# Expert stages: how the Pool engine prepares each scatter of finished expert rows

A Trainium2 kernel in raw Bass, reviewed for correctness before it was run.

## The reference

~~~python
import numpy as np
import jax
import jax.numpy as jnp
def _softmax(x, axis=-1):
    return jax.nn.softmax(x, axis=axis)
def _gelu(x):
    return jax.nn.gelu(x, approximate=True)
def _silu(x):
    return jax.nn.silu(x)
def _sigmoid(x):
    return jax.nn.sigmoid(x)
def _layernorm(x, axis=-1, eps=1e-05):
    m = jnp.mean(x, axis=axis, keepdims=True)
    v = jnp.var(x, axis=axis, keepdims=True)
    return (x - m) / jnp.sqrt(v + eps)
def _scatter_add(tgt, idx, src, axis=0):
    return tgt.at[idx].add(src)
def _segment_sum(src, seg, n):
    return jax.ops.segment_sum(src, seg, n)
kernel_name = 'mk_xattn_ffn_d2_seqx_r4_f485ff'
def setup_inputs(seed: int=0):
    np.random.seed(seed)
    _w = jnp.asarray
    def _rec_inputs():
        import jax
        import jax.numpy as jnp
        _rk = jax.random.key(seed)
        x = -0.0002928 + 1 * jax.random.normal(jax.random.fold_in(_rk, 1), (2, 1024, 256), jnp.float32)
        _lenS = 1024 - jax.random.randint(jax.random.fold_in(_rk, 7), (2,), 0, max(1, 1024 // 4) + 1, jnp.int32)
        _lenS2 = 154 - jax.random.randint(jax.random.fold_in(_rk, 8), (2,), 0, max(1, 154 // 4) + 1, jnp.int32)
        _ctx_1024P = jax.random.normal(jax.random.fold_in(_rk, 11), (2, 16, 256), jnp.float32)
        _ctx_1024c = jax.random.dirichlet(jax.random.fold_in(_rk, 511), 0.3 * jnp.ones((16,), jnp.float32), (2, 154))
        _ctx_1024t = jnp.einsum('bsk,bkd->bsd', _ctx_1024c, _ctx_1024P)
        _ctx_1024t = _ctx_1024t * jax.lax.rsqrt(jnp.mean(jnp.square(_ctx_1024t)) + 1e-12) * 0.953939
        ctx_1024 = -1.39393e-06 + 0.999914 * (_ctx_1024t + 0.3 * jax.random.normal(jax.random.fold_in(_rk, 611), (2, 154, 256), jnp.float32))
        return (x, ctx_1024)
    x, ctx_1024 = _rec_inputs()
    def _L0_xattn_setup():
        import jax, jax.numpy as jnp
        import numpy as np
        EMBED = 256
        HEADS = 16
        HEAD_DIM = EMBED // HEADS
        key = jax.random.key(seed)
        ks = jax.random.split(key, 11)
        B, S = (2, 512)
        scale = 1.0 / np.sqrt(EMBED)
        inp = {'Q': jax.random.normal(ks[0], (B, S, EMBED), jnp.float32), 'K': jax.random.normal(ks[1], (B, S, EMBED), jnp.float32), 'V': jax.random.normal(ks[2], (B, S, EMBED), jnp.float32), 'Wq': jax.random.normal(ks[3], (EMBED, EMBED), jnp.float32) * scale, 'bq': jnp.zeros((EMBED,), jnp.float32), 'Wk': jax.random.normal(ks[4], (EMBED, EMBED), jnp.float32) * scale, 'bk': jnp.zeros((EMBED,), jnp.float32), 'Wv': jax.random.normal(ks[5], (EMBED, EMBED), jnp.float32) * scale, 'bv': jnp.zeros((EMBED,), jnp.float32), 'Wo': jax.random.normal(ks[6], (EMBED, EMBED), jnp.float32) * scale, 'bo': jnp.zeros((EMBED,), jnp.float32)}
        return inp
    _L0_xattn_all = _L0_xattn_setup()
    _L0_xattn_in = {k: v for k, v in _L0_xattn_all.items() if k in ('Wq', 'bq', 'Wk', 'bk', 'Wv', 'bv', 'Wo', 'bo')}
    del _L0_xattn_all
    def _L0_ffn_setup():
        import jax, jax.numpy as jnp
        import numpy as np
        B, S, H, F, E = (4, 512, 256, 1024, 8)
        key = jax.random.key(seed)
        ks = jax.random.split(key, 8)
        s = 1.0 / np.sqrt(H)
        sf = 1.0 / np.sqrt(F)
        return {'x': jax.random.normal(ks[0], (B, S, H), jnp.float32), 'wr': jax.random.uniform(ks[1], (H, E), jnp.float32, -s, s), 'br': jax.random.uniform(ks[2], (E,), jnp.float32, -s, s), 'w1': jax.random.uniform(ks[3], (E, H, F), jnp.float32, -s, s), 'b1': jax.random.uniform(ks[4], (E, F), jnp.float32, -s, s), 'w2': jax.random.uniform(ks[5], (E, F, H), jnp.float32, -sf, sf), 'b2': jax.random.uniform(ks[6], (E, H), jnp.float32, -sf, sf)}
    _L0_ffn_all = _L0_ffn_setup()
    _L0_ffn_in = {k: v for k, v in _L0_ffn_all.items() if k in ('wr', 'br', 'w1', 'b1', 'w2', 'b2')}
    del _L0_ffn_all
    def _L1_xattn_setup():
        import jax, jax.numpy as jnp
        import numpy as np
        DIM = 256
        HEADS = 16
        DIM_HEAD = 64
        INNER = HEADS * DIM_HEAD
        MLP = 1024
        EPS = 1e-05
        def _layernorm(x, g, b):
            mu = jnp.mean(x, axis=-1, keepdims=True)
            var = jnp.mean(jnp.square(x - mu), axis=-1, keepdims=True)
            return (x - mu) * jax.lax.rsqrt(var + EPS) * g + b
        def _l2norm(x):
            n = jnp.sqrt(jnp.sum(jnp.square(x), axis=-1, keepdims=True))
            return x / jnp.maximum(n, 1e-12)
        def _split_heads(x, B, N):
            return x.reshape(B, N, HEADS, DIM_HEAD).transpose(0, 2, 1, 3)
        key = jax.random.key(seed)
        ks = jax.random.split(key, 16)
        B, N = (4, 512)
        s = 0.02
        return {'Q': jax.random.normal(ks[0], (B, N, DIM), jnp.float32), 'K': jax.random.normal(ks[1], (B, N, DIM), jnp.float32), 'V': jax.random.normal(ks[2], (B, N, DIM), jnp.float32), 'wq': jax.random.normal(ks[3], (DIM, INNER), jnp.float32) * s, 'wk': jax.random.normal(ks[4], (DIM, INNER), jnp.float32) * s, 'wv': jax.random.normal(ks[5], (DIM, INNER), jnp.float32) * s, 'wo': jax.random.normal(ks[6], (INNER, DIM), jnp.float32) * s, 'bo': jnp.zeros((DIM,), jnp.float32), 'w1': jax.random.normal(ks[7], (DIM, MLP), jnp.float32) * s, 'b1': jnp.zeros((MLP,), jnp.float32), 'w2': jax.random.normal(ks[8], (MLP, DIM), jnp.float32) * s, 'b2': jnp.zeros((DIM,), jnp.float32), 'ln1_g': jnp.ones((DIM,), jnp.float32), 'ln1_b': jnp.zeros((DIM,), jnp.float32), 'ln2_g': jnp.ones((DIM,), jnp.float32), 'ln2_b': jnp.zeros((DIM,), jnp.float32)}
    _L1_xattn_all = _L1_xattn_setup()
    _L1_xattn_in = {k: v for k, v in _L1_xattn_all.items() if k in ('wq', 'wk', 'wv', 'wo', 'bo', 'w1', 'b1', 'w2', 'b2', 'ln1_g', 'ln1_b', 'ln2_g', 'ln2_b')}
    del _L1_xattn_all
    def _L1_ffn_setup():
        import math
        import jax, jax.numpy as jnp
        import numpy as np
        B, S, H = (4, 1024, 256)
        FFN = 1024
        E = 16
        N_ZERO, N_COPY, N_CONST = (1, 1, 2)
        MLP_START = N_ZERO + N_COPY + N_CONST
        E_MLP = E - MLP_START
        TOP_K = 2
        CAP_FACTOR = 1.0
        EPS = 1e-05
        def _rmsnorm(x, w, eps):
            return x * jax.lax.rsqrt(jnp.mean(x * x, axis=-1, keepdims=True) + eps) * w
        key = jax.random.key(seed)
        ks = jax.random.split(key, 6)
        std = jnp.float32(0.02)
        return {'x': jax.random.normal(ks[0], (B, S, H), jnp.float32), 'norm_weight': jnp.ones((H,), jnp.float32), 'router_weight': jax.random.normal(ks[1], (E, H), jnp.float32) * std, 'router_bias': jnp.zeros((E,), jnp.float32), 'fc1_weight': jax.random.normal(ks[2], (E_MLP, FFN, H), jnp.float32) * std, 'fc1_bias': jnp.zeros((E_MLP, FFN), jnp.float32), 'fc2_weight': jax.random.normal(ks[3], (E_MLP, H, FFN), jnp.float32) * std, 'fc2_bias': jnp.zeros((E_MLP, H), jnp.float32), 'constant_vectors': jax.random.normal(ks[4], (N_CONST, H), jnp.float32) * std}
    _L1_ffn_all = _L1_ffn_setup()
    _L1_ffn_in = {k: v for k, v in _L1_ffn_all.items() if k in ('norm_weight', 'router_weight', 'router_bias', 'fc1_weight', 'fc1_bias', 'fc2_weight', 'fc2_bias', 'constant_vectors')}
    del _L1_ffn_all
    return {'x': x, 'ctx_1024': ctx_1024, 'L0_xattn_Wq': _L0_xattn_in['Wq'], 'L0_xattn_bq': _L0_xattn_in['bq'], 'L0_xattn_Wk': _L0_xattn_in['Wk'], 'L0_xattn_bk': _L0_xattn_in['bk'], 'L0_xattn_Wv': _L0_xattn_in['Wv'], 'L0_xattn_bv': _L0_xattn_in['bv'], 'L0_xattn_Wo': _L0_xattn_in['Wo'], 'L0_xattn_bo': _L0_xattn_in['bo'], 'L0_ffn_wr': _L0_ffn_in['wr'], 'L0_ffn_br': _L0_ffn_in['br'], 'L0_ffn_w1': _L0_ffn_in['w1'], 'L0_ffn_b1': _L0_ffn_in['b1'], 'L0_ffn_w2': _L0_ffn_in['w2'], 'L0_ffn_b2': _L0_ffn_in['b2'], 'L1_xattn_wq': _L1_xattn_in['wq'], 'L1_xattn_wk': _L1_xattn_in['wk'], 'L1_xattn_wv': _L1_xattn_in['wv'], 'L1_xattn_wo': _L1_xattn_in['wo'], 'L1_xattn_bo': _L1_xattn_in['bo'], 'L1_xattn_w1': _L1_xattn_in['w1'], 'L1_xattn_b1': _L1_xattn_in['b1'], 'L1_xattn_w2': _L1_xattn_in['w2'], 'L1_xattn_b2': _L1_xattn_in['b2'], 'L1_xattn_ln1_g': _L1_xattn_in['ln1_g'], 'L1_xattn_ln1_b': _L1_xattn_in['ln1_b'], 'L1_xattn_ln2_g': _L1_xattn_in['ln2_g'], 'L1_xattn_ln2_b': _L1_xattn_in['ln2_b'], 'L1_ffn_norm_weight': _L1_ffn_in['norm_weight'], 'L1_ffn_router_weight': _L1_ffn_in['router_weight'], 'L1_ffn_router_bias': _L1_ffn_in['router_bias'], 'L1_ffn_fc1_weight': _L1_ffn_in['fc1_weight'], 'L1_ffn_fc1_bias': _L1_ffn_in['fc1_bias'], 'L1_ffn_fc2_weight': _L1_ffn_in['fc2_weight'], 'L1_ffn_fc2_bias': _L1_ffn_in['fc2_bias'], 'L1_ffn_constant_vectors': _L1_ffn_in['constant_vectors']}
def reference(x, ctx_1024, L0_xattn_Wq, L0_xattn_bq, L0_xattn_Wk, L0_xattn_bk, L0_xattn_Wv, L0_xattn_bv, L0_xattn_Wo, L0_xattn_bo, L0_ffn_wr, L0_ffn_br, L0_ffn_w1, L0_ffn_b1, L0_ffn_w2, L0_ffn_b2, L1_xattn_wq, L1_xattn_wk, L1_xattn_wv, L1_xattn_wo, L1_xattn_bo, L1_xattn_w1, L1_xattn_b1, L1_xattn_w2, L1_xattn_b2, L1_xattn_ln1_g, L1_xattn_ln1_b, L1_xattn_ln2_g, L1_xattn_ln2_b, L1_ffn_norm_weight, L1_ffn_router_weight, L1_ffn_router_bias, L1_ffn_fc1_weight, L1_ffn_fc1_bias, L1_ffn_fc2_weight, L1_ffn_fc2_bias, L1_ffn_constant_vectors):
    import jax
    import jax.numpy as jnp
    def _L0_xattn_ref(Q, K, V, Wq, bq, Wk, bk, Wv, bv, Wo, bo):
        import jax, jax.numpy as jnp
        import numpy as np
        EMBED = 256
        HEADS = 16
        HEAD_DIM = EMBED // HEADS
        B, Sq, _ = Q.shape
        Sk = K.shape[1]
        q = Q @ Wq + bq
        k = K @ Wk + bk
        v = V @ Wv + bv
        q = q.reshape(B, Sq, HEADS, HEAD_DIM).transpose(0, 2, 1, 3)
        k = k.reshape(B, Sk, HEADS, HEAD_DIM).transpose(0, 2, 1, 3)
        v = v.reshape(B, Sk, HEADS, HEAD_DIM).transpose(0, 2, 1, 3)
        scores = jnp.einsum('bhqd,bhkd->bhqk', q, k) / jnp.sqrt(jnp.float32(HEAD_DIM))
        attn = jax.nn.softmax(scores, axis=-1)
        out = jnp.einsum('bhqk,bhkd->bhqd', attn, v)
        out = out.transpose(0, 2, 1, 3).reshape(B, Sq, EMBED)
        return out @ Wo + bo
    def _L0_ffn_ref(x, wr, br, w1, b1, w2, b2):
        import jax, jax.numpy as jnp
        import numpy as np
        B, S, H, F, E = (4, 512, 256, 1024, 8)
        scores = jnp.einsum('bsh,he->bse', x, wr) + br
        expert_id = jnp.argmax(scores, axis=-1)
        h = jnp.einsum('bsh,ehf->ebsf', x, w1) + b1[:, None, None, :]
        h = jax.nn.gelu(h, approximate=False)
        y = jnp.einsum('ebsf,efh->ebsh', h, w2) + b2[:, None, None, :]
        one_hot = jax.nn.one_hot(expert_id, E, dtype=x.dtype)
        out = jnp.einsum('ebsh,bse->bsh', y, one_hot)
        return out
    def _L1_xattn_ref(Q, K, V, wq, wk, wv, wo, bo, w1, b1, w2, b2, ln1_g, ln1_b, ln2_g, ln2_b):
        import jax, jax.numpy as jnp
        import numpy as np
        DIM = 256
        HEADS = 16
        DIM_HEAD = 64
        INNER = HEADS * DIM_HEAD
        MLP = 1024
        EPS = 1e-05
        def _layernorm(x, g, b):
            mu = jnp.mean(x, axis=-1, keepdims=True)
            var = jnp.mean(jnp.square(x - mu), axis=-1, keepdims=True)
            return (x - mu) * jax.lax.rsqrt(var + EPS) * g + b
        def _l2norm(x):
            n = jnp.sqrt(jnp.sum(jnp.square(x), axis=-1, keepdims=True))
            return x / jnp.maximum(n, 1e-12)
        def _split_heads(x, B, N):
            return x.reshape(B, N, HEADS, DIM_HEAD).transpose(0, 2, 1, 3)
        B, Nq, _ = Q.shape
        Nk = K.shape[1]
        Qn = _layernorm(Q, ln1_g, ln1_b)
        Kn = _layernorm(K, ln1_g, ln1_b)
        Vn = _layernorm(V, ln1_g, ln1_b)
        q = _split_heads(Qn @ wq, B, Nq)
        k = _split_heads(Kn @ wk, B, Nk)
        v = _split_heads(Vn @ wv, B, Nk)
        qn = _l2norm(q)
        kn = _l2norm(k)
        attn = jnp.einsum('bhqd,bhkd->bhqk', qn, kn)
        out = jnp.einsum('bhqk,bhkd->bhqd', attn, v)
        out = out.transpose(0, 2, 1, 3).reshape(B, Nq, INNER)
        x = Q + out @ wo + bo
        xn = _layernorm(x, ln2_g, ln2_b)
        h = jax.nn.gelu(xn @ w1 + b1, approximate=False)
        return x + h @ w2 + b2
    def _L1_ffn_ref(x, norm_weight, router_weight, router_bias, fc1_weight, fc1_bias, fc2_weight, fc2_bias, constant_vectors):
        import math
        import jax, jax.numpy as jnp
        import numpy as np
        B, S, H = (4, 1024, 256)
        FFN = 1024
        E = 16
        N_ZERO, N_COPY, N_CONST = (1, 1, 2)
        MLP_START = N_ZERO + N_COPY + N_CONST
        E_MLP = E - MLP_START
        TOP_K = 2
        CAP_FACTOR = 1.0
        EPS = 1e-05
        def _rmsnorm(x, w, eps):
            return x * jax.lax.rsqrt(jnp.mean(x * x, axis=-1, keepdims=True) + eps) * w
        Bsz, Sl, Hd = x.shape
        N = Bsz * Sl
        CAP = int(math.ceil(CAP_FACTOR * N * TOP_K / E))
        x_flat = x.reshape(N, Hd)
        xn = _rmsnorm(x_flat, norm_weight, EPS)
        logits = xn @ router_weight.T + router_bias
        probs = jax.nn.softmax(logits, axis=-1)
        gate_vals, expert_idx = jax.lax.top_k(probs, TOP_K)
        e_flat = expert_idx.reshape(-1)
        g_flat = gate_vals.reshape(-1)
        oh = jax.nn.one_hot(e_flat, E, dtype=jnp.int32)
        pos = jnp.sum(jnp.cumsum(oh, axis=0) * oh, axis=-1) - 1
        keep = pos < CAP
        slot = jnp.clip(pos, 0, CAP - 1)
        tok = jnp.repeat(jnp.arange(N), TOP_K)
        contrib = xn[tok] * keep[:, None].astype(x.dtype)
        dispatch = jnp.zeros((E, CAP, Hd), x.dtype).at[e_flat, slot].add(contrib)
        out_zero = jnp.zeros((N_ZERO, CAP, Hd), x.dtype)
        out_copy = dispatch[N_ZERO:N_ZERO + N_COPY]
        out_const = jnp.broadcast_to(constant_vectors[:, None, :], (N_CONST, CAP, Hd))
        dm = dispatch[MLP_START:]
        h = jnp.einsum('ech,efh->ecf', dm, fc1_weight) + fc1_bias[:, None, :]
        h = jax.nn.gelu(h, approximate=False)
        out_mlp = jnp.einsum('ecf,ehf->ech', h, fc2_weight) + fc2_bias[:, None, :]
        expert_out = jnp.concatenate([out_zero, out_copy, out_const, out_mlp], axis=0)
        gathered = expert_out[e_flat, slot]
        w = g_flat * keep.astype(g_flat.dtype)
        combined = (gathered * w[:, None]).reshape(N, TOP_K, Hd).sum(axis=1)
        gate_sums = w.reshape(N, TOP_K).sum(axis=1, keepdims=True)
        out = combined / jnp.where(gate_sums > 0, gate_sums, 1.0)
        return out.reshape(Bsz, Sl, Hd)
    x = x + _L0_xattn_ref(_layernorm(x, axis=-1), ctx_1024, ctx_1024, L0_xattn_Wq, L0_xattn_bq, L0_xattn_Wk, L0_xattn_bk, L0_xattn_Wv, L0_xattn_bv, L0_xattn_Wo, L0_xattn_bo)
    x = x + _L0_ffn_ref(_layernorm(x, axis=-1), L0_ffn_wr, L0_ffn_br, L0_ffn_w1, L0_ffn_b1, L0_ffn_w2, L0_ffn_b2)
    x = x + _L1_xattn_ref(_layernorm(x, axis=-1), ctx_1024, ctx_1024, L1_xattn_wq, L1_xattn_wk, L1_xattn_wv, L1_xattn_wo, L1_xattn_bo, L1_xattn_w1, L1_xattn_b1, L1_xattn_w2, L1_xattn_b2, L1_xattn_ln1_g, L1_xattn_ln1_b, L1_xattn_ln2_g, L1_xattn_ln2_b)
    x = x + _L1_ffn_ref(_layernorm(x, axis=-1), L1_ffn_norm_weight, L1_ffn_router_weight, L1_ffn_router_bias, L1_ffn_fc1_weight, L1_ffn_fc1_bias, L1_ffn_fc2_weight, L1_ffn_fc2_bias, L1_ffn_constant_vectors)
    return x
_drawn_inputs = setup_inputs
def setup_inputs(seed=0):
    import zlib
    import numpy as np
    out = dict(_drawn_inputs(seed))
    spreads = {'L0_xattn_bq': (0.0, 0.1),
     'L0_xattn_bk': (0.0, 2.0),
     'L0_xattn_bv': (0.0, 0.1),
     'L0_xattn_bo': (0.0, 0.1),
     'L1_xattn_bo': (0.0, 0.1),
     'L1_xattn_b1': (0.0, 0.413),
     'L1_xattn_b2': (0.0, 0.1),
     'L1_xattn_ln1_g': (1.0, 0.2),
     'L1_xattn_ln1_b': (0.0, 0.1),
     'L1_xattn_ln2_g': (1.0, 0.6),
     'L1_xattn_ln2_b': (0.0, 0.8),
     'L1_ffn_norm_weight': (1.0, 0.2),
     'L1_ffn_router_bias': (0.0, 0.1),
     'L1_ffn_fc1_bias': (0.0, 0.8),
     'L1_ffn_fc2_bias': (0.0, 0.301)}
    factors = {'L0_ffn_b1': 3.868, 'L0_ffn_b2': 2.894, 'L1_ffn_constant_vectors': 25.168}
    for name, (base, spread) in spreads.items():
        noise = np.random.default_rng([zlib.crc32(name.encode()), seed]).standard_normal(out[name].shape)
        drawn = base * np.exp(spread * noise) if base else spread * noise
        out[name] = jnp.asarray(drawn.astype(out[name].dtype))
    for name, factor in factors.items():
        out[name] = (out[name] * factor).astype(out[name].dtype)
    return out
~~~

## The kernel before

This version passed the check below.

Parts that the change does not touch are left out, as marked.

~~~python
import math
from contextlib import ExitStack
import concourse.bass as bass
from concourse import mybir
F32 = mybir.dt.float32
I32 = mybir.dt.int32
U32 = mybir.dt.uint32
ACT = mybir.ActivationFunctionType
ALU = mybir.AluOpType
X_AXIS = mybir.AxisListType.X
P = 128
D = 256
KC = D // P
BATCH, SEQ, CTX = 2, 1024, 154
N = BATCH * SEQ
TILES = N // P
TPB = SEQ // P
CTX_SPLIT = ((0, P), (P, CTX - P))
EPS = 1e-5
H0, HD0 = 16, 16
HALF_HEADS = P // HD0
HALVES = H0 // HALF_HEADS
GROUP = 4
GROUPS = H0 // GROUP
GW = GROUP * CTX
ROWS = HALF_HEADS * CTX
CHUNKS = -(-ROWS // P)
PADDED = CHUNKS * P
FILLS = ((0, 4), (4, 4), (8, CHUNKS - 8))
NF = len(FILLS)
VW = HD0 + 1
PAIR0 = [min(P * c // CTX, HALF_HEADS - 2) for c in range(CHUNKS)]
E0, F = 8, 1024
FC = F // P
# ... lines 35 to 37 left out
INNER = H1 * HD1
IC = INNER // P
E1, PLAIN = 16, 4
MLPS = E1 - PLAIN
CAP = N * 2 // E1
ROWS1 = MLPS * CAP
ZM = 4
SLOT_STORES = -(-ROWS0 // (ZM * P)) + -(-ROWS1 // (ZM * P))
SKIP = 1 << 20
ROUTER_BANKS = (0, 1, 7)
SMALL = (
# ... lines 49 to 57 left out
BROADCAST = {"bo0", "bo1", "mb2", "br0", "br1", "nw", "cv", "bv0", "order0", "order1", "thresh0",
             "before0", "tile_no", "base1"}
PLAIN_WIDTH = sum(math.prod(s[1:]) for n, s in SMALL if n not in BROADCAST)
SPREAD_WIDTH = sum(math.prod(s[1:]) for n, s in SMALL if n in BROADCAST)
# ... lines 62 to 75 left out
class Core:
# ... lines 77 to 79 left out
    def stage_semaphore(self, name):
        self.count += 1
        sem = self.nc.alloc_semaphore(name=f"{name}_{self.count}")
# ... lines 83 to 114 left out
def inverse_roots(k, pool, sums, powers):
    pool.wait_ge(sums, 1)
    k.nc.gpsimd.tensor_tensor(k.rstd[:, :], k.rstd[:, :], k.half_neg[:, 0:TILES],
                              ALU.pow).then_inc(powers, 1)
def context_stage(k):
    nc = k.nc
    with ExitStack() as own_memory:
        def sb(name, shape, dt=F32):
            return own_memory.enter_context(nc.sbuf_tensor(name, shape, dt))
        def sem(name):
            return k.stage_semaphore(name)
        ctxT = sb("ctxT", [P, KC, BATCH, CTX])
        C = sb("C", [P, BATCH, 2, D])
# ... lines 128 to 144 left out
        with nc.Block() as block:
            @block.sync
            def _(sp):
# ... lines 148 to 177 left out
                for rows, buffer in ((ROWS0, k.slots0), (ROWS1, k.slots1)):
                    for a in range(0, rows, ZM * P):
                        m = min(ZM, (rows - a) // P)
                        sp.dma_start(buffer[a:a + m * P, :].rearrange("(p m) d -> p m d", m=m),
                                     k.zeros[:, 0:m, :]).then_inc(k.zeroed, 16)
                sp.wait_ge(k.w0_in, 32)
            @block.scalar
            def _(act):
                act.dma_start(k.plain_pack[:, :], k.ap["plain_pack"]).then_inc(plain_in, 16)
                act.dma_start(k.spread_pack[:, :],
                              k.ap["spread_pack"].to_broadcast((P, SPREAD_WIDTH))).then_inc(spread_in, 16)
            @block.gpsimd
            def _(pool):
                nc.gpsimd.memset(v0_rows[:, :, :, CHUNKS - 1, :], 0.0).then_inc(cleared, 1)
                nc.gpsimd.memset(k.zeros[:, :, 0:D], 0.0).then_inc(cleared, 1)
                nc.gpsimd.memset(k.zeros[:, :, D:D + 1], float(SKIP)).then_inc(cleared, 1)
                pool.wait_ge(consts_set, 2)
                inverse_roots(k, pool, x_sums, x_roots)
                pool.wait_ge(ctx_sums, 1)
                nc.gpsimd.tensor_tensor(crs[:, :, :], crs[:, :, :],
                                        k.half_neg[:, 0:4].rearrange("p (b j) -> p b j", b=2),
                                        ALU.pow).then_inc(ctx_roots, 1)
                pool.wait_ge(spread_in, 16)
                for q in range(4):
                    pool.wait_ge(x_kept, q + 1)
                    x = k.X[:, q * TILES // 4:(q + 1) * TILES // 4, :]
                    nc.gpsimd.tensor_tensor(x, x, wide(k.small["bo0"], (P, TILES // 4, D), 1),
                                            ALU.add).then_inc(xb, 1)
                pool.wait_ge(xb, 4)
# ... lines 207 to 303 left out
def attention0_stage(k):
    nc = k.nc
    k.stage_begins()
    with ExitStack() as own_memory:
        def sb(name, shape, dt=F32):
            return own_memory.enter_context(nc.sbuf_tensor(name, shape, dt))
        def sem(name):
            return k.stage_semaphore(name)
# ... lines 312 to 316 left out
        O = sb("O", [P, H0, HD0])
# ... lines 318 to 332 left out
        BANK_T, BANK_V, BANK_M = 4, 6, 7
        M = k.PS[:, BANK_M, :]
        def group_bank(g):
            return 2 * (g % 2)
        with nc.Block() as block:
            @block.tensor
            def _(pe):
# ... lines 340 to 429 left out
                project_o(TILES - 1)
            @block.gpsimd
            def _(pool):
                def stage_in(t):
                    at_least(pool, x_turned, t)
                    nc.gpsimd.tensor_copy(xin[:, :], k.XN[:, t, :]).then_inc(x_in_ready, 1)
                k.clear_spent()
                stage_in(0)
# ... lines 438 to 441 left out
                def raise_scores(t, h):
                    for g in (2 * h, 2 * h + 1):
                        act.wait_ge(shifted, 4 * t + g + 1)
                        part = k.probs[:, h, (g % 2) * GW:(g % 2 + 1) * GW]
                        nc.scalar.activation(part, part, ACT.Exp, scale=HD0 ** -0.5).then_inc(raised, 1)
                def keep_turned(t, h):
                    at_least(act, summed, 2 * t + h - 1)
                    for f, (c0, m) in enumerate(FILLS):
                        act.wait_ge(turned, 2 * NF * t + NF * h + f + 1)
                        nc.scalar.activation(
                            pT[:, h, c0:c0 + m, :],
                            k.PS[:, BANK_T + (NF * h + f) % 2, 0:m * P].rearrange("p (c q) -> p c q", c=m),
                            ACT.Copy).then_inc(turned_kept, 1)
                def keep_o(t):
                    act.wait_ge(o_turned, t + 1)
                    nc.scalar.activation(oT[:, :, :], M[:, 0:D].rearrange("p (c q) -> p c q", c=KC),
                                         ACT.Copy).then_inc(oT_ready, 1)
                def tile(t, before):
                    if before:
                        keep_turned(t - 1, 1)
                    raise_scores(t, 0)
                    keep_turned(t, 0)
                    if before:
                        keep_o(t - 1)
                    raise_scores(t, 1)
                tile(0, False)
                tile(1, True)
                with act.Fori(2, TILES) as t:
                    tile(t, True)
                keep_turned(TILES - 1, 1)
                keep_o(TILES - 1)
            @block.vector
            def _(dve):
                own = Own(dve, dve_own)
                def shift(t, g):
                    h = g // 2
                    scores = k.PS[:, group_bank(g):group_bank(g) + 2, 0:2 * CTX].rearrange(
                        "p q (h k) -> p q h k", h=2)
                    top = peak[:, g, :].rearrange("p (q h) -> p q h", q=2)
                    dve.wait_ge(scored, 4 * t + g + 1)
                    own.then(nc.vector.tensor_reduce(top, scores, X_AXIS, ALU.max))
                    at_least(dve, turned, 2 * NF * (t - 1) + NF * (h + 1))
                    for q in range(2):
                        a = (g % 2) * GW + q * 2 * CTX
                        last = nc.vector.tensor_tensor(
                            k.probs[:, h, a:a + 2 * CTX].rearrange("p (h k) -> p h k", h=2),
                            scores[:, q, :, :],
                            peak[:, g, 2 * q:2 * q + 2].rearrange("p (h a) -> p h a", a=1)
                            .to_broadcast((P, 2, CTX)), ALU.subtract)
                    last.then_inc(shifted, 1)
                def keep_x(t):
                    dve.wait_ge(x_turned, t + 1)
                    nc.vector.tensor_copy(xT[:, :, :], M[:, 0:D].rearrange("p (c q) -> p c q", c=KC))\
                        .then_inc(xT_ready, 1)
                def keep_q(t):
                    dve.wait_ge(q_made, t + 1)
                    for h in range(HALVES):
                        last = nc.vector.tensor_scalar(qT[:, h, :], M[:, h * P:(h + 1) * P],
                                                       k.small["bq0"][:, h:h + 1], None, ALU.add)
                    last.then_inc(qT_ready, 1)
                def divide(t, h):
                    out = k.PS[:, BANK_V, 0:HALF_HEADS * VW].rearrange("p (h v) -> p h v", v=VW)
                    part = inv[:, h * HALF_HEADS:(h + 1) * HALF_HEADS].rearrange("p (h a) -> p h a", a=1)
                    dve.wait_ge(summed, 2 * t + h + 1)
                    own.then(nc.vector.reciprocal(part, out[:, :, HD0:VW]))
                    at_least(dve, o_turned, t)
                    nc.vector.tensor_tensor(O[:, h * HALF_HEADS:(h + 1) * HALF_HEADS, :], out[:, :, 0:HD0],
                                            part.to_broadcast((P, HALF_HEADS, HD0)),
                                            ALU.mult).then_inc(divided, 1)
                def add_x(t):
                    dve.wait_ge(o_made, t + 1)
                    nc.vector.tensor_tensor(k.X[:, t, :], M[:, 0:D], k.X[:, t, :], ALU.add)\
                        .then_inc(x_added, 1)
                    dve.wait_ge(x_added, t + 1)
                    nc.vector.bn_stats(k.stats[:, t, :], k.X[:, t, :])
                def tile(t, before, after):
                    shift(t, 0)
                    shift(t, 1)
                    if after:
                        keep_x(t + 1)
                    if before:
                        divide(t - 1, 1)
                    shift(t, 2)
                    shift(t, 3)
                    if after:
                        keep_q(t + 1)
                    divide(t, 0)
                    if before:
                        add_x(t - 1)
                keep_x(0)
                keep_q(0)
                tile(0, False, True)
                tile(1, True, True)
                with dve.Fori(2, TILES - 1) as t:
                    own.enter(t, 2, GROUPS + HALVES)
                    tile(t, True, True)
                own.leave(TILES - 3)
                tile(TILES - 1, True, False)
                divide(TILES - 1, 1)
                add_x(TILES - 1)
def experts_stage(k, layer, count, blocks, slots, made, expert_of):
    nc = k.nc
    w1, w2, b1, b2 = (k.ap[f"{layer}{w}"] for w in ("w1", "w2", "b1", "b2"))
    W = blocks * P
    HB = W * FC // 512
    CPB = FC // HB
    BANK_X, BANK_Y = 4, 5
    with ExitStack() as own_memory:
        def sb(name, shape, dt=F32):
            return own_memory.enter_context(nc.sbuf_tensor(f"{layer}_{name}", shape, dt))
        def sem(name):
            return k.stage_semaphore(f"{layer}_{name}")
        rows = sb("rows", [P, 2, blocks, D + 1])
        numbers = sb("numbers", [P, count, blocks])
        to = sb("to", [P, 2, blocks], U32)
        xT = sb("rowsT", [P, 2, KC, W])
        hT = sb("hT", [P, 2, FC, W])
        w1_sb = sb("w1_sb", [P, 2, KC, F])
        w2_sb = sb("w2_sb", [P, 2, FC, D])
        b1_sb = sb("b1_sb", [P, 2, FC])
        b2_sb = sb("b2_sb", [P, 2, D])
        y = sb("y", [P, 2, blocks, D])
        rows_in = [sem(f"rows_in{r}") for r in range(2)]
        w1_in = [sem(f"w1_in{r}") for r in range(2)]
        w2_in = [sem(f"w2_in{r}") for r in range(2)]
        b1_in = [sem(f"b1_in{r}") for r in range(2)]
        b2_in = [sem(f"b2_in{r}") for r in range(2)]
        stored = [sem(f"stored{r}") for r in range(2)]
        turned, xT_ready = sem("rows_turned"), sem("rowsT_ready")
        upped = sem("upped")
        bent = sem("bent")
        downed, y_ready, numbered = sem("downed"), sem("y_ready"), sem("numbered")
        def after(i, back=0):
            j, r = i
            return 2 * j + r + 1 - back
        def pairs(eng, one):
            one((0, 0), True, False)
            one((0, 1), False, False)
            one((1, 0), False, False)
            with eng.Fori(1, count // 2 - 1) as j:
                one((j, 1), False, False)
                one((j + 1, 0), False, False)
            one((count // 2 - 1, 1), False, True)
        def before(i):
            j, r = i
            return (j, 0) if r else (j - 1, 1)
        def behind(i):
            j, r = i
            return (j + 1, 0) if r else (j, 1)
        def load_second(eng, i):
            j, r = i
            e = expert_of(eng, 2 * j + r)
            eng.dma_start(b2_sb[:, r, :], b2[bass.ds(e, 1), :].to_broadcast((P, D))).then_inc(b2_in[r], 16)
            eng.dma_start(w2_sb[:, r, :, :], w2[bass.ds(e, 1), :, :, :]
                          .rearrange("a p c d -> p (a c) d")).then_inc(w2_in[r], 16)
        with nc.Block() as block:
            @block.sync
            def _(sp):
                def load(i):
                    j, r = i
                    tile = 2 * j + r
                    e = expert_of(sp, tile)
                    at_least(sp, numbered, after(i, 2))
                    sp.dma_start(rows[:, r, :, :],
                                 slots.rearrange("(i n p) d -> i p n d", p=P, n=blocks)[bass.ds(tile, 1), :, :, :]
                                 .rearrange("a p n d -> p (a n) d")).then_inc(rows_in[r], 16)
                    at_least(sp, upped, HB * after(i, 2))
                    sp.dma_start(w1_sb[:, r, :, :], w1[bass.ds(e, 1), :, :, :]
                                 .rearrange("a p c f -> p (a c) f")).then_inc(w1_in[r], 16)
                    at_least(sp, bent, HB * after(i, 2))
                    sp.dma_start(b1_sb[:, r, :], b1[bass.ds(e, 1), :, :].rearrange("a p f -> p (a f)"))\
                        .then_inc(b1_in[r], 16)
                load((0, 0))
                load_second(sp, (0, 0))
                load((0, 1))
                load_second(sp, (0, 1))
                with sp.Fori(1, count // 2) as j:
                    load((j, 0))
                    load((j, 1))
            @block.tensor
            def _(pe):
                def turn(i):
                    j, r = i
                    pe.wait_ge(rows_in[r], 16 * (j + 1))
                    at_least(pe, xT_ready, after(i, 1))
                    for n in range(blocks):
                        for c in range(KC):
                            last = nc.tensor.transpose(k.PS[:, BANK_X, c * W + n * P:c * W + (n + 1) * P],
                                                       rows[:, r, n, c * P:(c + 1) * P], k.ident)
                    last.then_inc(turned, 1)
                def up(i, first):
                    j, r = i
                    pe.wait_ge(w1_in[r], 16 * (j + 1))
                    pe.wait_ge(xT_ready, after(i))
                    for q in range(HB):
                        if not first:
                            at_least(pe, bent, HB * after(i, 2) + q + 1)
                        for f in range(q * CPB, (q + 1) * CPB):
                            for c in range(KC):
                                last = nc.tensor.matmul(
                                    k.PS[:, q, (f - q * CPB) * W:(f - q * CPB + 1) * W],
                                    w1_sb[:, r, c, f * P:(f + 1) * P], xT[:, r, c, :],
                                    start=c == 0, stop=c == KC - 1)
                        last.then_inc(upped, 1)
                def down(i):
                    j, r = i
                    pe.wait_ge(w2_in[r], 16 * (j + 1))
                    pe.wait_ge(bent, HB * after(i))
                    at_least(pe, y_ready, after(i, 2))
                    for n in range(blocks):
                        for f in range(FC):
                            last = nc.tensor.matmul(k.PS[:, BANK_Y + r, n * D:(n + 1) * D],
                                                    hT[:, r, f, n * P:(n + 1) * P], w2_sb[:, r, f, :],
                                                    start=f == 0, stop=f == FC - 1)
                    last.then_inc(downed, 1)
                def tile(i, first, last):
                    up(i, first)
                    if not last:
                        turn(behind(i))
                    if not first:
                        down(before(i))
                turn((0, 0))
                pairs(pe, tile)
                down((count // 2 - 1, 1))
            @block.scalar
            def _(act):
                def bend(i):
                    j, r = i
                    act.wait_ge(b1_in[r], 16 * (j + 1))
                    at_least(act, downed, after(i, 2))
                    for q in range(HB):
                        act.wait_ge(upped, HB * after(i, 1) + q + 1)
                        for f in range(q * CPB, (q + 1) * CPB):
                            last = nc.scalar.activation(
                                hT[:, r, f, :], k.PS[:, q, (f - q * CPB) * W:(f - q * CPB + 1) * W],
                                ACT.Gelu, bias=b1_sb[:, r, f:f + 1])
                        last.then_inc(bent, 1)
                def tile(i, first, last):
                    bend(i)
                    if not first and not last:
                        act.wait_ge(y_ready, after(before(i)))
                        load_second(act, behind(i))
                pairs(act, tile)
            @block.gpsimd
            def _(pool):
                def store(i):
                    pool.wait_ge(y_ready, after(i))
                    pool.wait_ge(k.zeroed, 16)
                    for n in range(blocks):
                        nc.gpsimd.indirect_dma_start(
                            out=made, out_offset=bass.IndirectOffsetOnAxis(ap=to[:, i[1], n:n + 1], axis=0),
                            in_=y[:, i[1], n, :], in_offset=None, bounds_check=made.shape[0] - 1,
                            oob_is_err=False).then_inc(stored[i[1]], 16)
                pairs(pool, lambda i, first, last: store(i))
                for r in range(2):
                    pool.wait_ge(stored[r], 16 * blocks * (count // 2))
            @block.vector
            def _(dve):
                def keep_x(i):
                    j, r = i
                    dve.wait_ge(turned, after(i))
                    at_least(dve, upped, HB * after(i, 2))
                    nc.vector.tensor_copy(xT[:, r, :, :],
                                          k.PS[:, BANK_X, 0:KC * W].rearrange("p (c w) -> p c w", c=KC))\
                        .then_inc(xT_ready, 1)
                    nc.vector.tensor_copy(numbers[:, bass.ds(2 * j + r, 1), :],
                                          rows[:, r:r + 1, :, D]).then_inc(numbered, 1)
                def keep_y(i):
                    j, r = i
                    dve.wait_ge(b2_in[r], 16 * (j + 1))
                    dve.wait_ge(downed, after(i))
                    at_least(dve, stored[r], 16 * blocks * j)
                    dve.wait_ge(numbered, after(i))
                    nc.vector.tensor_copy(to[:, r:r + 1, :], numbers[:, bass.ds(2 * j + r, 1), :])
                    nc.vector.tensor_tensor(
                        y[:, r, :, :], k.PS[:, BANK_Y + r, 0:blocks * D].rearrange("p (n d) -> p n d", n=blocks),
                        b2_sb[:, r:r + 1, :].to_broadcast((P, blocks, D)), ALU.add).then_inc(y_ready, 1)
                def tile(i, first, last):
                    if not last:
                        keep_x(behind(i))
                    if not first:
                        keep_y(before(i))
                keep_x((0, 0))
                pairs(dve, tile)
                keep_y((count // 2 - 1, 1))
def router_tensor(k, pe, experts, weights, xn_ready, turned, hT, hT_ready, scored):
    nc = k.nc
    for t in range(TILES + 2):
        if t < TILES:
            pe.wait_ge(xn_ready, t + 1)
            at_least(pe, hT_ready, t - 2)
            for c in range(KC):
                last = nc.tensor.transpose(k.PS[:, ROUTER_BANKS[t % 3], c * P:(c + 1) * P],
                                           k.XN[:, t, c * P:(c + 1) * P], k.ident)
            last.then_inc(turned, 1)
        if t > 1:
            pe.wait_ge(hT_ready, t - 1)
            for c in range(KC):
                last = nc.tensor.matmul(k.PS[:, 2, (t - 2) * experts:(t - 1) * experts], hT[:, (t - 2) % 3, c, :],
                                        weights[:, c, :], start=c == 0, stop=c == KC - 1)
            last.then_inc(scored, 1)
def router_scalar(k, act, turned, hT, hT_ready, scored):
    for t in range(TILES):
        act.wait_ge(turned, t + 1)
        at_least(act, scored, t - 2)
        k.nc.scalar.activation(hT[:, t % 3, :, :],
                               k.PS[:, ROUTER_BANKS[t % 3], 0:D].rearrange("p (c q) -> p c q", c=KC),
                               ACT.Copy).then_inc(hT_ready, 1)
def running_sum(k, own, source, odd, even):
    nc = k.nc
    for step, to in ((1, odd), (2, even), (4, odd), (8, even)):
        nc.vector.tensor_copy(to[:, 0:step, :], source[:, 0:step, :])
        own.then(nc.vector.tensor_tensor(to[:, step:TILES, :], source[:, step:TILES, :],
                                         source[:, 0:TILES - step, :], ALU.add))
        source = to
def first_of_largest(k, own, one_hot, scores, top, order, experts):
    nc = k.nc
    shape = (P, TILES, experts)
    own.then(nc.vector.tensor_reduce(top, scores, X_AXIS, ALU.max))
    own.then(nc.vector.tensor_tensor(one_hot, scores, wide(top, shape, 2), ALU.is_equal))
    own.then(nc.vector.tensor_tensor(one_hot, one_hot, wide(order, shape, 1), ALU.mult))
    own.then(nc.vector.tensor_reduce(top, one_hot, X_AXIS, ALU.max))
    own.then(nc.vector.tensor_tensor(one_hot, one_hot, wide(top, shape, 2), ALU.is_equal))
def route0_stage(k):
    nc = k.nc
    with ExitStack() as own_memory:
        def sb(name, shape, dt=F32):
            return own_memory.enter_context(nc.sbuf_tensor(name, shape, dt))
        def sem(name):
            return k.stage_semaphore(name)
        hT = sb("hT0", [P, 3, KC, P])
        logits = sb("logits", [P, TILES, E0])
        one_hot = sb("one_hot", [P, TILES, E0])
        upto, part_sum = sb("upto", [P, TILES + 1, E0]), sb("part_sum", [P, TILES, E0])
        place = sb("place", [P, TILES, E0])
        top = sb("top", [P, TILES])
        grid = sb("grid", [P, E0, TILES])
        tiles_of = sb("tiles_of", [P, E0])
        start = sb("start", [P, E0])
        square = sb("square", [P, E0, E0])
        over = sb("over", [P, SLOT_TILES0, E0])
        expert = sb("expert", [P, SLOT_TILES0])
        slot = sb("slot", [P, TILES])
        dve_own, sums, powers = sem("dve_own"), sem("sums"), sem("powers")
        xn_ready, turned, hT_ready, scored = sem("xn_ready"), sem("turned"), sem("hT_ready"), sem("scored")
        chosen, ranked, slots_ready, scattered = sem("chosen"), sem("ranked"), sem("slots_ready"), sem("scattered")
        kn = sb("kn", [P, BATCH, 2, INNER])
        vn = sb("vn", [P, BATCH, 2, INNER])
        sq = sb("sq", [P, INNER])
        kvT = sb("kvT", [P, 2, P])
        ss = sb("ss", [P, BATCH, 2, H1])
        k_made, v_made, sq_made, v_taken = sem("k_made"), sem("v_made"), sem("sq_made"), sem("v_taken")
        k_copied, k_sums, k_roots, kn_ready = sem("k_copied"), sem("k_sums"), sem("k_roots"), sem("kn_ready")
        kvT_made, kvT_ready, m_made, m_taken = sem("kvT_made"), sem("kvT_ready"), sem("m_made"), sem("m_taken")
        BANK_K, BANK_V = 3, 5
        BANK_R = 2
        RANKS, COUNTS = TILES * E0, 2 * TILES * E0
        PAIR_BANKS, M_BANKS = (0, 1), (7, 3)
        with nc.Block() as block:
            @block.tensor
            def _(pe):
                def keys(n):
                    project(n, k.wk1, BANK_K, k_copied, k_made)
# ... lines 805 to 851 left out
            def _(act):
# ... lines 853 to 870 left out
                for n in range(BATCH * IC):
                    b, i = divmod(n, IC)
                    act.wait_ge(m_made, n + 1)
                    nc.scalar.activation(k.keyval1[:, b, i, :], k.PS[:, M_BANKS[n % 2], 0:D],
                                         ACT.Copy).then_inc(m_taken, 1)
            @block.gpsimd
            def _(pool):
                def root_keys(n):
                    b, j = divmod(n, 2)
                    rows = CTX_SPLIT[j][1]
                    pool.wait_ge(k_sums, n + 1)
                    nc.gpsimd.tensor_tensor(ss[0:rows, b, j, :], ss[0:rows, b, j, :],
                                            k.half_pos[0:rows, 0:H1], ALU.pow).then_inc(k_roots, 1)
                inverse_roots(k, pool, sums, powers)
                root_keys(0)
                root_keys(1)
                pool.wait_ge(k.zeroed, 16 * SLOT_STORES)
                pool.wait_ge(slots_ready, 1)
                for t in range(TILES):
                    nc.gpsimd.indirect_dma_start(
                        out=k.slots0, out_offset=bass.IndirectOffsetOnAxis(ap=k.slot0[:, t:t + 1], axis=0),
                        in_=k.rows_out[:, t, :], in_offset=None).then_inc(scattered, 16)
# ... lines 893 to 970 left out
def attention1_stage(k):
    nc = k.nc
    k.stage_begins()
    with ExitStack() as own_memory:
        def sb(name, shape, dt=F32):
            return own_memory.enter_context(nc.sbuf_tensor(name, shape, dt))
        def sem(name):
            return k.stage_semaphore(name)
# ... lines 979 to 1005 left out
        x1_summed, x1_rooted, xh1_ready, xh1_turned, xh1T_ready = (sem(n) for n in (
            "x1_summed", "x1_rooted", "xh1_ready", "xh1_turned", "xh1T_ready"))
        upped, bent, downed, x_ready, xn_free = (sem(n) for n in (
            "upped", "bent", "downed", "x_ready", "xn_free"))
        BANK_Q, BANK_QT, BANK_H, BANK_Y, BANK_T = 0, 2, 4, 6, 7
        with nc.Block() as block:
            @block.sync
            def _(sp):
# ... lines 1014 to 1020 left out
                for a in range(0, 2 * N, ZM * P):
                    sp.dma_start(k.made1[a:a + ZM * P, :].rearrange("(p m) d -> p m d", m=ZM),
                                 k.zeros[:, :, 0:D]).then_inc(k.zeroed, 16)
                sp.wait_ge(w_in, 48)
            def turns(eng, one):
# ... lines 1026 to 1037 left out
            def _(pe):
# ... lines 1039 to 1087 left out
                def g(t, last_x1):
                    pe.wait_ge(bent, 2 * t + 2)
                    pe.wait_ge(x1_ready, last_x1)
                    for f in range(FC):
                        last = nc.tensor.matmul(k.PS[:, BANK_Y, 0:D], hT[:, f, :], w2[:, f, :],
                                                start=f == 0, stop=f == FC - 1)
                    last.then_inc(downed, 1)
                def turn(s, steps, batch=0):
                    for step in steps:
# ... lines 1097 to 1114 left out
            def _(act):
# ... lines 1116 to 1126 left out
                def bend(t):
                    at_least(act, downed, t)
                    for q in range(2):
                        act.wait_ge(upped, 2 * t + q + 1)
# ... lines 1131 to 1142 left out
                turns(act, turn)
            @block.gpsimd
            def _(pool):
                k.clear_spent()
                inverse_roots(k, pool, sums, powers)
                pool.wait_ge(sums2, 1)
                nc.gpsimd.tensor_tensor(rstd2[:, :], rstd2[:, :], k.half_neg[:, 0:TILES], ALU.pow)\
                    .then_inc(powers2, 1)
                def root_q(t):
                    pool.wait_ge(q_summed, t + 1)
                    at_least(pool, qn_ready, t)
                    nc.gpsimd.tensor_tensor(rn[:, :], ss[:, :], k.half_pos[:, 0:H1], ALU.pow)\
                        .then_inc(q_rooted, 1)
                def root_x1(t):
                    pool.wait_ge(x1_summed, t + 1)
                    nc.gpsimd.tensor_tensor(rs1[:, :], rs1[:, :], k.half_neg[:, 0:1], ALU.pow)\
                        .then_inc(x1_rooted, 1)
                def turn(s, steps, batch=0):
# ... lines 1161 to 1167 left out
            def _(dve):
# ... lines 1169 to 1237 left out
                def finish(t):
                    dve.wait_ge(downed, t + 1)
                    nc.vector.tensor_tensor(k.X[:, t, :], k.PS[:, BANK_Y, 0:D], k.X[:, t, :], ALU.add)\
                        .then_inc(x_ready, 1)
# ... lines 1242 to 1271 left out
def route1_stage(k):
    nc = k.nc
    with ExitStack() as own_memory:
        def sb(name, shape, dt=F32):
            return own_memory.enter_context(nc.sbuf_tensor(name, shape, dt))
        def sem(name):
            return k.stage_semaphore(name)
# ... lines 1279 to 1294 left out
        with nc.Block() as block:
# ... lines 1296 to 1304 left out
            def _(act):
# ... lines 1306 to 1313 left out
                nc.scalar.activation(probs[:, :, :], probs[:, :, :], ACT.Exp).then_inc(raised, 1)
            @block.gpsimd
            def _(pool):
                inverse_roots(k, pool, sums, powers)
                pool.wait_ge(sums2, 1)
                nc.gpsimd.tensor_tensor(square[:, :], square[:, :], k.half_neg[:, 0:TILES], ALU.pow)\
                    .then_inc(powers2, 1)
                pool.wait_ge(k.zeroed, 16 * (SLOT_STORES + 2 * N // (ZM * P)))
                for n in range(2):
                    pool.wait_ge(rows_known, n + 1)
                    if n:
                        pool.wait_ge(scattered, 16 * TILES)
                        nc.gpsimd.tensor_scalar(k.rows_out[:, :, D], k.rows_out[:, :, D], float(N), None, ALU.add)\
                            .then_inc(numbers_set, 1)
                        pool.wait_ge(numbers_set, 1)
                    for t in range(TILES):
                        nc.gpsimd.indirect_dma_start(
                            out=k.slots1, out_offset=bass.IndirectOffsetOnAxis(ap=k.slot1[:, n, t:t + 1], axis=0),
                            in_=k.rows_out[:, t, :], in_offset=None, bounds_check=ROWS1 - 1,
# ... lines 1333 to 1408 left out
def combine_stage(k):
    nc = k.nc
    with ExitStack() as own_memory:
        def sem(name):
            return k.stage_semaphore(name)
        Y = own_memory.enter_context(nc.sbuf_tensor("Y", [P, 2, TILES, D], F32))
        PART = TILES // 4
# ... lines 1416 to 1441 left out
def build(nc, ap, out, until=9):
    with ExitStack() as ctx:
        def sb(name, shape, dt=F32):
            return ctx.enter_context(nc.sbuf_tensor(name, shape, dt))
        def sem(name):
            return ctx.enter_context(nc.semaphore(name))
        k = Core()
        k.nc, k.ap, k.out = nc, ap, out
        k.slots0 = nc.dram_tensor("slots0", [ROWS0, D + 1], F32, kind="Internal").ap()
        k.made0 = nc.dram_tensor("made0", [N, D], F32, kind="Internal").ap()
        k.slots1 = nc.dram_tensor("slots1", [ROWS1, D + 1], F32, kind="Internal").ap()
        k.heads0 = nc.dram_tensor("heads0", [BATCH, H0, CTX, HD0], F32, kind="Internal").ap()
        k.made1 = nc.dram_tensor("made1", [2 * N, D], F32, kind="Internal").ap()
# ... lines 1455 to 1457 left out
        k.zeros = sb("zeros", [P, ZM, D + 1])
        k.zeroed = sem("zeroed")
        k.stats = sb("stats", [P, TILES, 6])
        k.mv = sb("mv", [P, TILES, 2])
# ... lines 1462 to 1474 left out
        k.PS = ctx.enter_context(nc.psum_tensor("PS", [P, 8, 512], F32))
        k.slot0 = sb("slot0", [P, TILES], U32)
        k.expert0 = sb("expert0", [P, SLOT_TILES0], I32)
        with ExitStack() as keyval:
            def sb_kv(name, shape):
                return keyval.enter_context(nc.sbuf_tensor(name, shape, F32))
# ... lines 1481 to 1483 left out
            k.kv_w_in = keyval.enter_context(nc.semaphore("kv_w_in"))
            with ExitStack() as first:
                def sb1(name, shape):
                    return first.enter_context(nc.sbuf_tensor(name, shape, F32))
# ... lines 1488 to 1516 left out
def kernel(**inputs):
# ... lines 1518 to 1523 left out
    for name, a in laid.items():
        arrays[f"in_{name}"] = a
        ap[name] = nc.dram_tensor(f"in_{name}", a.shape, mybir.dt.from_np(a.dtype), kind="ExternalInput").ap()
    out = nc.dram_tensor("out_0", [N, D], F32, kind="ExternalOutput").ap()
# ... lines 1528 to 1586 left out
~~~

## The change

Before scattering a finished expert tile, Pool now touches that tile itself: a one-column `tensor_tensor` reads `y` into a small scratch tile `seen` and counts on a new semaphore `seen_y`. This replaces the per-tile wait on `k.zeroed`, which earlier stages have already satisfied on the same engine. The indirect stores, their offsets and their completion counts stay as they were, in both expert layers.

~~~diff
--- before.py
+++ after.py
@@ -553,8 +553,9 @@
             return k.stage_semaphore(f"{layer}_{name}")
         rows = sb("rows", [P, 2, blocks, D + 1])
         numbers = sb("numbers", [P, count, blocks])
         to = sb("to", [P, 2, blocks], U32)
+        seen = sb("seen", [P, 1])
         xT = sb("rowsT", [P, 2, KC, W])
         hT = sb("hT", [P, 2, FC, W])
         w1_sb = sb("w1_sb", [P, 2, KC, F])
         w2_sb = sb("w2_sb", [P, 2, FC, D])
@@ -569,9 +570,9 @@
         stored = [sem(f"stored{r}") for r in range(2)]
         turned, xT_ready = sem("rows_turned"), sem("rowsT_ready")
         upped = sem("upped")
         bent = sem("bent")
-        downed, y_ready, numbered = sem("downed"), sem("y_ready"), sem("numbered")
+        downed, y_ready, numbered, seen_y = (sem(n) for n in ("downed", "y_ready", "numbered", "seen_y"))
         def after(i, back=0):
             j, r = i
             return 2 * j + r + 1 - back
         def pairs(eng, one):
@@ -685,9 +686,10 @@
             @block.gpsimd
             def _(pool):
                 def store(i):
                     pool.wait_ge(y_ready, after(i))
-                    pool.wait_ge(k.zeroed, 16)
+                    nc.gpsimd.tensor_tensor(seen[:, :], y[:, i[1], 0, 0:1], y[:, i[1], 0, 0:1],
+                                            ALU.add).then_inc(seen_y, 1)
                     for n in range(blocks):
                         nc.gpsimd.indirect_dma_start(
                             out=made, out_offset=bass.IndirectOffsetOnAxis(ap=to[:, i[1], n:n + 1], axis=0),
                             in_=y[:, i[1], n, :], in_offset=None, bounds_check=made.shape[0] - 1,
~~~

## The check

The check is the build for the chip, then a run in the instruction-level simulator with its race detector on. The run must end, and the outputs must be finite and agree with the reference within bounds. The ways it can end:

A. it passes
B. a data race: two accesses to the same memory (SBUF, PSUM or DRAM) that nothing orders, a PSUM bank conflict among them
C. a semaphore race: a wait that different increments can meet, or an increment or clear that is not ordered with a wait and can change what the wait sees
D. deadlock or hang: instructions wait on each other for ever, whether the build finds the cycle, the simulator stops, or the run times out
E. NaN or inf turns up in an output or on the way
F. wrong values: finite, but they differ from the reference by more than the check allows
G. a read of memory that was never written or still holds another tile's data, or an access out of bounds
H. the build refuses the kernel: no space, an operand or instruction that the hardware rules do not allow, or a check of the builder such as low-precision accumulation
I. the chip stops the program with an error

## The review, before the run

**The removed wait.** `pool.wait_ge(k.zeroed, 16)` guarded the zero fills.
- Layer 0: Pool already ran `pool.wait_ge(k.zeroed, 16 * SLOT_STORES)` in `route0_stage`.
- Layer 1: Pool waited for `16 * (SLOT_STORES + 2 * N // (ZM * P))` in `route1_stage`, which covers all 8 fills of `made1`.
- The removed line asked for 16 of a count already far higher. Its loss opens nothing.

**Counts.** `pairs` calls (0,0), (0,1), (1,0), then two tiles per trip for j = 1 to count/2 - 2, then the last tile, so `count` calls in all.
- Each `stored[r]` still receives `16 * blocks` per call. The closing wait `16 * blocks * (count // 2)` still matches.
- `y_ready` is unchanged.
- `seen_y` rises by one per call and no line waits on it. It cannot hang anything, and it orders nothing.

**Operands and space.** `y[:, i[1], 0, 0:1]` and `seen[:, :]` are both [128, 1] fp32 in SBUF. Pool already runs fp32 `tensor_tensor` with `ALU.add` elsewhere. `seen` costs four bytes of data per partition, and each expert stage takes one more semaphore. No PSUM is involved.

**Read of `y` after DVE's write.** The new read follows `pool.wait_ge(y_ready, after(i))`, and `y_ready` is incremented by the instruction that writes `y`. All of `y[:, r]` is written by then, so nothing is uninitialised.

**Next write of `y` after the new read.** DVE rewrites `y[:, r]` for (j+1, r) behind `at_least(dve, stored[r], 16 * blocks * j)`, evaluated with the next j. With two blocks, the rewrite for j = 1 waits for 32.
- Those increments come from the indirect DMAs, so they prove that the DMAs have finished reading `y`.
- They do not prove that Pool's `tensor_tensor` has finished. It stands before the DMAs in Pool's program, but the DMA issue does not wait for `seen_y`.
- The kernel itself treats Pool compute and a following Pool DMA as unordered. `route1_stage` puts `pool.wait_ge(numbers_set, 1)` between its `tensor_scalar` and the stores.
- The Trainium skill's GPSIMD reference says that consecutive Pool instructions are no barrier between the eight cores and that completion gates only what waits on the instruction's semaphore.
- The only path from this read to DVE's rewrite therefore runs through issue order. A detector that follows completions has no edge here.

**Scratch tile `seen`.** One [P, 1] tile is written by every call with no rotation.
- Between call i and call i+1 Pool waits only for `y_ready` of tile i+1. DVE produces that after stores of the same parity, that is tile i-1 and earlier.
- Nothing waits for the write of call i before call i+1 writes the same bytes. Each core rewrites its own partitions in order, so the value is harmless, but no semaphore orders the pair.
- Elsewhere the visible code orders overlapping reuse on one engine: `own.then` on DVE, `qn_ready` before `rn` is rewritten.

**Semaphore clearing.** `clear_spent` in `attention1_stage` presumably clears layer 0's `seen_y`. The clear is on Pool in a later block. It is probably ordered by the block's end, which is not shown.

**Numerics.** `seen` is read by nothing, so outputs cannot change. `to` still waits on `numbered`, and its next write stays behind `stored[r]`.

**Least trusted place.** The line `.then_inc(seen_y, 1)` with no matching wait. Adding `pool.wait_ge(seen_y, after(i))` before the stores would close both pairs: the DMAs would then start only after the read and the write of `seen` had finished. The change passes only if the detector lets engine order stand for completion, both between two Pool writes and between a Pool read and a later Pool DMA.

Chances: A 30%, B 59%, C 5%, D 1%, E 0.5%, F 1%, G 1%, H 2%, I 0.5%.

Forecast: B

## The result

The version failed with a data race.

~~~text
RaceCondition: Single-core race (core 0)
WRITE(e0_seen) without proper synchronization with prior op WRITE(e0_seen) which is Pool instruction #52, but this WRITE is only synchronized with Pool instructions through #51.
Prior Instruction I-2528 :  PL TensorTensor wait:S[e0_y_ready_82]>=1 out=[dt.float32@e0_seen_set:[[1, 128], [1, 1]]] in=[dt.float32@e0_y_set:[[512, 128], [1, 1]], dt.float32@e0_y_set:[[512, 128], [1, 1]]] op=AluOpType.add  update:S[e0_seen_y_84]++1
Current Instruction I-2533 :  PL TensorTensor wait:S[e0_y_ready_82]>=2 out=[dt.float32@e0_seen_set:[[1, 128], [1, 1]]] in=[dt.float32@e0_y_set+256:[[512, 128], [1, 1]], dt.float32@e0_y_set+256:[[512, 128], [1, 1]]] op=AluOpType.add  update:S[e0_seen_y_84]++1
~~~

## The repair

A later version passed the same check. Against the failing version:

~~~diff
--- before.py
+++ after.py
@@ -548,36 +548,36 @@
     BANK_X, BANK_Y = 4, 5
     with ExitStack() as own_memory:
         def sb(name, shape, dt=F32):
             return own_memory.enter_context(nc.sbuf_tensor(f"{layer}_{name}", shape, dt))
         def sem(name):
             return k.stage_semaphore(f"{layer}_{name}")
         rows = sb("rows", [P, 2, blocks, D + 1])
         numbers = sb("numbers", [P, count, blocks])
         to = sb("to", [P, 2, blocks], U32)
-        seen = sb("seen", [P, 1])
+        seen = sb("seen", [P, count])
         xT = sb("rowsT", [P, 2, KC, W])
         hT = sb("hT", [P, 2, FC, W])
         w1_sb = sb("w1_sb", [P, 2, KC, F])
         w2_sb = sb("w2_sb", [P, 2, FC, D])
         b1_sb = sb("b1_sb", [P, 2, FC])
         b2_sb = sb("b2_sb", [P, 2, D])
         y = sb("y", [P, 2, blocks, D])
         rows_in = [sem(f"rows_in{r}") for r in range(2)]
         w1_in = [sem(f"w1_in{r}") for r in range(2)]
         w2_in = [sem(f"w2_in{r}") for r in range(2)]
         b1_in = [sem(f"b1_in{r}") for r in range(2)]
         b2_in = [sem(f"b2_in{r}") for r in range(2)]
         stored = [sem(f"stored{r}") for r in range(2)]
         turned, xT_ready = sem("rows_turned"), sem("rowsT_ready")
         upped = sem("upped")
         bent = sem("bent")
-        downed, y_ready, numbered, seen_y = (sem(n) for n in ("downed", "y_ready", "numbered", "seen_y"))
+        downed, y_ready, numbered = sem("downed"), sem("y_ready"), sem("numbered")
         def after(i, back=0):
             j, r = i
             return 2 * j + r + 1 - back
         def pairs(eng, one):
             one((0, 0), True, False)
             one((0, 1), False, False)
             one((1, 0), False, False)
             with eng.Fori(1, count // 2 - 1) as j:
                 one((j, 1), False, False)
@@ -681,20 +681,20 @@
                     bend(i)
                     if not first and not last:
                         act.wait_ge(y_ready, after(before(i)))
                         load_second(act, behind(i))
                 pairs(act, tile)
             @block.gpsimd
             def _(pool):
                 def store(i):
                     pool.wait_ge(y_ready, after(i))
-                    nc.gpsimd.tensor_tensor(seen[:, :], y[:, i[1], 0, 0:1], y[:, i[1], 0, 0:1],
-                                            ALU.add).then_inc(seen_y, 1)
+                    nc.gpsimd.tensor_tensor(seen[:, bass.ds(2 * i[0] + i[1], 1)], k.half_neg[:, 0:1], k.half_neg[:, 0:1],
+                                            ALU.add)
                     for n in range(blocks):
                         nc.gpsimd.indirect_dma_start(
                             out=made, out_offset=bass.IndirectOffsetOnAxis(ap=to[:, i[1], n:n + 1], axis=0),
                             in_=y[:, i[1], n, :], in_offset=None, bounds_check=made.shape[0] - 1,
                             oob_is_err=False).then_inc(stored[i[1]], 16)
                 pairs(pool, lambda i, first, last: store(i))
                 for r in range(2):
                     pool.wait_ge(stored[r], 16 * blocks * (count // 2))
             @block.vector
~~~

## Which parts matter

Each of these was run through the same check:

- only the part of the repair at lines 557 to 557 (from `seen = sb("seen", [P, 1])`) of the failing version: was refused by the build ("AssertionError: tensor_tensor free size mismatch: AP[0] has 24 elements per partition, AP[1] has 1 elements per partition /   line 697, in _: pairs(pool, lambda i, first, last: store(i)) /   line 579, in pairs: one((0, 0), True, False)")
- only the part of the repair at lines 690 to 691 (from `nc.gpsimd.tensor_tensor(seen[:, :], y[:, i[1], 0, 0:1], y[:, i[1], 0, `) of the failing version: was refused by the build ("IndexError: For AP AP { tensor: Py(0x7f0c64fe9d00), offset: Int(0), ap: BoxedI64Pairs([[1, 128], [1, 1]]), const_val: None, runtime_checks: RuntimeChecks(None), dep_tracking_offset: None }, index DynSlice(start=1, size=1, step=1), with start_max=1, for dimension 1 is out of range [0, 1). This range may be overly conservative - you can refine it with nc.s_assert_within/ge/le() /   line 697, in _: pairs(pool, lambda i, first, last: store(i)) /   line 580, in pairs: one((0, 1), False, False)")
- the repair without its part at lines 557 to 557 (from `seen = sb("seen", [P, 1])`) of the failing version: was refused by the build ("IndexError: For AP AP { tensor: Py(0x7f6a0f6f9c60), offset: Int(0), ap: BoxedI64Pairs([[1, 128], [1, 1]]), const_val: None, runtime_checks: RuntimeChecks(None), dep_tracking_offset: None }, index DynSlice(start=1, size=1, step=1), with start_max=1, for dimension 1 is out of range [0, 1). This range may be overly conservative - you can refine it with nc.s_assert_within/ge/le() /   line 697, in _: pairs(pool, lambda i, first, last: store(i)) /   line 580, in pairs: one((0, 1), False, False)")
- the repair without its part at lines 574 to 574 (from `downed, y_ready, numbered, seen_y = (sem(n) for n in ("downed", "y_rea`) of the failing version: passed the check

## Why

**The fault.** The change adds one scratch tile, `seen = sb("seen", [P, 1])`, and writes all of it in every call of `store`: `nc.gpsimd.tensor_tensor(seen[:, :], ...)`. Each call therefore writes the bytes that the call before it wrote. The instruction ends in `.then_inc(seen_y, 1)`, but no line waits on `seen_y`, so nothing learns that a write has finished.

**The two instructions.** `pairs` calls `store` with (0, 0) and then (0, 1). `after` gives 1 and 2, which match the waits `S[e0_y_ready_82]>=1` and `>=2` in the message. The second instruction reads `y` at offset 256. A row of `y` is 512 elements, which is 2 * `blocks` * 256, so `blocks` is 1 in this layer and 256 is the start of `y[:, 1, 0, :]`. The two reported writes are the first two calls, both into `e0_seen`.

**Why nothing orders them.** Between the two writes Pool only issues the indirect DMA of the first tile and waits for `y_ready` to reach 2. That increment comes from DVE's `keep_y((0, 1))`, which waits on `b2_in`, `downed`, `stored` and `numbered`. With j = 0 the `stored` wait asks for 16 * 1 * 0 = 0.

None of these waits follows from the completion of Pool's first `tensor_tensor`. Hence the message: the second write is "only synchronized with Pool instructions through #51", while the first is #52. Program order on Pool does not count as completion for this checker.

**What the repair does.** It makes `seen` `[P, count]` and writes `seen[:, bass.ds(2 * i[0] + i[1], 1)]`. Every call has its own tile number, 0 to `count` - 1, so no two writes share a byte. The build error shows `count` as 24 in the run that stopped there.

The same edit takes both inputs from `k.half_neg` instead of `y` and drops the increment. The pair of overlapping writes is really gone, not hidden. The instruction no longer touches `y`, however, and its result is still read by nothing.

**What the part runs decide.** The wider tile alone and the new instruction alone were each refused by the build, with a free-size mismatch and an index out of range. The repair without the wider tile was refused as well. These two parts must go together for the build to accept them; the refusals by themselves say nothing about the race.

The repair without the edit at line 574 passed, so the allocation of `seen_y` plays no part. The deleted `pool.wait_ge(k.zeroed, 16)` never came back, and the repaired version passed, so its removal was not the fault.

**What is not settled.** No run separates the three edits inside lines 690 to 691. DVE rewrites `y[:, r]` behind `stored[r]`, which counts DMAs and not Pool's read of `y`. The report stopped at the write pair, so whether that read would have been reported next is open; the repair removes it anyway. Layer 1 uses the same code, but no message about it is shown.

A smaller repair would be `pool.wait_ge(seen_y, after(i))` after the `tensor_tensor` and before the stores. It would order each write of `seen` before the next, and each read of `y` before the DMAs that count on `stored` (not run).

## On a chip

Probably no harm, and mainly the checker objects. By the Trainium skill's GPSIMD Engine Reference each core serves its own 16 partitions of every instruction and starts the next one when it has finished its share, so one core writes the same bytes twice in turn; and in the code shown nothing reads `seen`, so neither its value nor a late read of `y` could reach an output. This assumes that the block's end, which is not shown, waits for the last write of `seen` before its memory is used again.

## The review in hindsight

The forecast of B was right, and the reported pair is in the review. The step that decided it was "Nothing waits for the write of call i before call i+1 writes the same bytes", reached by following `y_ready` back to DVE and finding that its `stored` wait covers only tiles of the same parity, i-1 and earlier. Noting that no line waits on `seen_y` closed the last way out.

The review also argued that no edge orders Pool's read of `y` before DVE's rewrite. The checker stopped at the two writes of `seen`, on the second call, so the result does not settle that point. Its example "With two blocks, the rewrite for j = 1 waits for 32" does not fit the layer that failed: the message's row of 512 elements gives one block, so the wait there asks for 16. The conclusion does not depend on that number. The proposed wait on `seen_y` remains not run.

## What to carry to other kernels

When a change adds a scratch output that nobody reads, check its write against its own next write: for a tile that Pool writes on every call, look for a slot of its own per call, for a wait that follows from the previous write's completion, or for an explicit drain between the two writes. A `then_inc` with no matching wait orders nothing, and in this check the order of two Pool instructions did not stand for completion. Follow the wait before the second write back to its producer and ask whether it depends on the first write having finished; on the first trips a wait of the form count times j asks for zero.
